# A change to a kernel

A Trainium2 kernel in raw Bass for eight cores. Each change is traced through the code before it is run; then its result is given, and at the end why.

## The inputs

From the reference program:

~~~python
kernel_name = 'mk_decoder_postln_d2_seqx_r8_d0ede3'
~~~

The reference program's inputs, by name, type and shape, before any split over the cores:

~~~text
x: float32 [16, 64, 512]
ctx_4096: float32 [16, 64, 512]
L0_attn_weight_qkv: float32 [6144, 512]
L0_attn_weight_proj: float32 [512, 4096]
L0_xattn_Wq: float32 [512, 512]
L0_xattn_bq: float32 [512]
L0_xattn_Wk: float32 [512, 512]
L0_xattn_bk: float32 [512]
L0_xattn_Wv: float32 [512, 512]
L0_xattn_bv: float32 [512]
L0_xattn_interference: float32 [16, 4, 4]
L0_xattn_amp: float32 [1]
L0_xattn_Wo: float32 [512, 512]
L0_xattn_bo: float32 [512]
L0_ffn_W_base: float32 [512, 512]
L0_ffn_b_base: float32 [512]
L0_ffn_W_router: float32 [8, 512]
L0_ffn_b_router: float32 [8]
L0_ffn_lora_A: float32 [8, 512, 16]
L0_ffn_lora_B: float32 [8, 16, 512]
L1_attn_Wq: float32 [4096, 512]
L1_attn_Wk: float32 [1024, 512]
L1_attn_Wv: float32 [1024, 512]
L1_attn_Wo: float32 [512, 4096]
L1_xattn_Wq: float32 [512, 512]
L1_xattn_bq: float32 [512]
L1_xattn_Wk: float32 [512, 128]
L1_xattn_bk: float32 [128]
L1_xattn_Wv: float32 [512, 128]
L1_xattn_bv: float32 [128]
L1_xattn_Wo: float32 [512, 512]
L1_xattn_bo: float32 [512]
L1_ffn_router_w: float32 [512, 16]
L1_ffn_router_b: float32 [16]
L1_ffn_router_bias: float32 [16]
L1_ffn_ew1: float32 [16, 512, 128]
L1_ffn_eb1: float32 [16, 128]
L1_ffn_ew2: float32 [16, 512, 128]
L1_ffn_eb2: float32 [16, 128]
L1_ffn_ew3: float32 [16, 128, 512]
L1_ffn_eb3: float32 [16, 512]
L1_ffn_sw1: float32 [512, 256]
L1_ffn_sb1: float32 [256]
L1_ffn_sw2: float32 [512, 256]
L1_ffn_sb2: float32 [256]
L1_ffn_sw3: float32 [256, 512]
L1_ffn_sb3: float32 [512]
~~~

## The kernel

This version passes the check below. Parts that the changes do not touch are left out, as marked.

~~~python
from contextlib import ExitStack
import numpy as np
import concourse.bass as bass
from concourse import mybir
F32 = mybir.dt.float32
F32R = mybir.dt.float32r
ALU = mybir.AluOpType
ACT = mybir.ActivationFunctionType
AX = mybir.AxisListType
CORES = 8
P = 128
SEQ_A, SEQ_B, DM = 16, 64, 512
BATCHES = SEQ_A // CORES
KC = DM // P
GROUPS, QPG, HD = 8, 4, 128
HEADS = GROUPS * QPG
SB = SEQ_B
KEYS = SEQ_A * SEQ_B
PAIR_KEYS = 2 * SEQ_A
PAIRS = SEQ_B // 2
QUARTERS = 4
QUARTER_PAIRS = PAIRS // QUARTERS
# ... lines 23 to 25 left out
BLOCK = 1024
# ... lines 27 to 30 left out
def wait(engine, semaphore, value):
    if value > 0:
        engine.wait_ge(semaphore, value)
# ... lines 34 to 37 left out
def bcast(ap, dim, n):
    shape = list(ap.shape)
    shape.insert(dim, n)
    return ap.unsqueeze(dim).broadcast_to(shape)
class WeightStream:
# ... lines 43 to 52 left out
    def block(self, width, used_by, split=False):
# ... lines 54 to 72 left out
    def high(self, act, n):
        m, w = self.split_at[n], self.widths[n]
        self.arrived(act, n)
        if m >= SPLIT_SLOTS:
            act.wait_ge(*self.used_by[self.split[m - SPLIT_SLOTS]])
        self.nc.scalar.copy(self.w_hi[:, m % SPLIT_SLOTS, 0:w], self.raw[:, n % RAW_SLOTS, 0:w]).then_inc(self.hi_done, 1)
    def low(self, dve, n):
        m, w = self.split_at[n], self.widths[n]
        dve.wait_ge(self.hi_done, m + 1)
        dve.tensor_tensor(self.w_lo[:, m % SPLIT_SLOTS, 0:w], self.raw[:, n % RAW_SLOTS, 0:w],
                          self.w_hi[:, m % SPLIT_SLOTS, 0:w].bitcast(F32), ALU.subtract).then_inc(self.lo_done, 1)
# ... lines 84 to 91 left out
    def columns(self, n, start, stop):
        return self.raw[:, n % RAW_SLOTS, start:stop]
class Core:
    def __init__(self, nc, ctx, d):
        self.nc, self.d = nc, d
        sb = lambda name, shape, dt=F32: ctx.enter_context(nc.sbuf_tensor(name, shape, dt))
        self.stream = WeightStream(nc, ctx, d["weights"])
        self.x = sb("x", [P, DM])
        self.xT = sb("xT", [P, KC, P])
        self.ident = sb("ident", [P, P])
        self.ctx_raw = sb("ctx_raw", [P, KC, P])
        self.bank = ctx.enter_context(nc.psum_tensor("banks", [P, 8, 512], F32))
        self.sem = lambda name: nc.alloc_semaphore(name=name)
        self.norm_semaphores = [self.sem("norm_" + name) for name in Norm.NAMES]
        self.cross_semaphores = [self.sem("cross_" + name) for name in CrossAttention.NAMES]
        self.still = sb("still", [P, P])
        self.still_set = self.sem("still_set")
        self.eps = sb("eps", [P, 1])
# ... lines 110 to 112 left out
    def project(self, pe, out, blocks, n, start=True, stop=True, source=None, chunks=range(KC), norm=None):
        x = self.xT if source is None else source
        per_block = KC // len(blocks)
        for k in chunks:
# ... lines 117 to 120 left out
            col = k % per_block * n
# ... lines 122 to 124 left out
    def busy(self, pe, b, n):
        for _ in range(n):
            pe.matmul(self.bank[:, b, 0:P], self.still[:], self.still[:], start=True, stop=True, skip_group_check=True)
    def residual(self, pe, out, start):
        return pe.matmul(out, self.ident[:], self.x[:], start=start, stop=False, skip_group_check=True)
class Norm:
    CHAIN = 6
    NAMES = ("step", "dev_done", "normed", "turned", "x_front_done", "x_back_done")
    def __init__(self, core, ctx, name, i, out_bank, turn_banks, out_done):
        self.core, self.nc, self.i = core, core.nc, i
        sb = lambda n, shape: ctx.enter_context(core.nc.sbuf_tensor(f"{name}_{n}", shape, F32))
        self.stats, self.mv = sb("stats", [P, 6]), sb("mv", [P, 2])
        self.neg_half, self.dev, self.rstd, self.newton, self.unused = [sb(n, [P, 1]) for n in ("neg_half", "dev", "rstd", "newton", "unused")]
        self.step, self.dev_done, self.normed, self.turned, self.x_front_done, self.x_back_done = core.norm_semaphores
        self.out, self.turn_banks = core.bank[:, out_bank, :], [core.bank[:, b, 0:P] for b in turn_banks]
        self.out_done = out_done
        self.rows_done, self.rows_turned = [(a, KC * (i + 1)) for a in (self.normed, self.turned)]
    def rows(self, dve):
        nc, x = self.nc, self.core.x
        dve.wait_ge(*self.out_done)
        nc.vector.bn_stats(self.stats[:], self.out).then_inc(self.step, 1)
# ... lines 146 to 154 left out
        dve.wait_ge(self.step, self.CHAIN * self.i + 5)
        nc.vector.scalar_tensor_tensor(out=self.rstd[:], in0=self.newton[:], scalar=1.5, in1=self.rstd[:],
                                       op0=ALU.add, op1=ALU.mult).then_inc(self.step, 1)
        dve.wait_ge(self.step, self.CHAIN * self.i + 6)
        for k in range(KC):
# ... lines 160 to 165 stand in the diff
        if after is not None:
            self.nc.scalar.activation(self.unused[:], self.mv[:, 1:2], after)
# ... lines 168 to 187 left out
    def __init__(self, core, ctx, name, widths, rows={}):
# ... lines 189 to 201 left out
class ColumnAttention:
    def __init__(self, core, ctx):
        self.core, self.nc = core, core.nc
        sb = lambda name, shape, dt=F32, where=ctx: where.enter_context(core.nc.sbuf_tensor(f"l0a_{name}", shape, dt))
# ... lines 206 to 208 left out
        self.prob = sb("prob", [P, QUARTERS, QUARTER_PAIRS, PAIR_KEYS])
        self.top, self.total, self.inv = [sb(n, [P, QUARTERS, QUARTER_PAIRS]) for n in ("top", "total", "inv")]
        self.oT_hi, self.oT_lo = [sb(n, [P, 2, QPG, P], F32R) for n in ("oT_hi", "oT_lo")]
        self.probT = sb("probT", [P, JS, P])
# ... lines 213 to 226 left out
        block = core.stream.block
        self.wq, self.wk = {}, {}
# ... lines 229 to 234 left out
        self.wv, self.wo = [], {}
# ... lines 236 to 241 left out
        self.last = (self.out_done, 2 * GROUPS)
    def sync(self, sp):
        core, d = self.core, self.core.d
# ... lines 245 to 257 left out
        core, bank, stream = self.core, self.core.bank, self.core.stream
# ... lines 259 to 278 left out
        def scores(q, j):
            wait(pe, self.masked, q - 1)
            for c in range(KC):
                for i in range(4):
                    pair = QUARTER_PAIRS * q + 4 * j + i
                    mm = pe.matmul(bank[i * PAIR_KEYS:(i + 1) * PAIR_KEYS, q % 2, j * P:(j + 1) * P],
                                   self.xkT[:, c, pair * PAIR_KEYS:(pair + 1) * PAIR_KEYS],
                                   self.qk[:, c, 4 * pair:4 * pair + 4, :].rearrange("p t h -> p (t h)"),
                                   start=c == 0, stop=c == KC - 1, skip_group_check=True, tile_position=(0, i * PAIR_KEYS))
            if j == 1:
                mm.then_inc(self.scores_done, 1)
# ... lines 290 to 297 left out
        def turn_probs(q):
            pe.wait_ge(self.prob_ready, q + 1)
            for j in range(2):
                mm = pe.transpose(bank[:, self.prob_bank(q), j * P:(j + 1) * P],
                                  self.prob[:, q, 4 * j:4 * j + 4, :].rearrange("p a b -> p (a b)"), core.ident[:])
            mm.then_inc(self.prob_turned, 1)
# ... lines 304 to 334 left out
        def output(g):
            pe.wait_ge(self.o_lo_done, g + 1)
            for h in range(QPG):
                if h % 2 == 0:
                    stream.ready(pe, self.wo[g][h // 2])
                w_hi, w_lo = stream.halves(self.wo[g][h // 2], h % 2 * DM, (h % 2 + 1) * DM)
                mm = three_pass(pe, bank[:, 2, :], self.oT_hi[:, g % 2, h, :], self.oT_lo[:, g % 2, h, :], w_hi, w_lo,
                                False, g == GROUPS - 1 and h == QPG - 1)
                if h % 2 == 1:
                    mm.then_inc(self.out_done, 1)
# ... lines 345 to 391 left out
        blocks = [n for pair in self.wo.values() for n in pair]
        return blocks[2:3] if g == 0 else blocks[2 * g + 1:2 * g + 3]
    def scalar(self, act):
        nc, bank, stream = self.nc, self.core.bank, self.core.stream
# ... lines 396 to 409 left out
        def exponent(q):
            act.wait_ge(self.shifted, q + 1)
            nc.scalar.activation(self.prob[:, q], self.prob[:, q], ACT.Exp, scale=float(HD) ** -0.5).then_inc(self.exp_done, 1)
# ... lines 413 to 438 left out
        nc, bank, stream = self.nc, self.core.bank, self.core.stream
# ... lines 440 to 453 left out
    def vector_softmax(self, dve):
        nc, bank = self.nc, self.core.bank
# ... lines 456 to 460 left out
        def shift(q):
            scores = bank[:, 2 + q % 2, 0:2 * P].rearrange("p (a b) -> p a b", b=PAIR_KEYS)
            dve.wait_ge(self.scores_turned, q + 1)
            nc.vector.tensor_reduce(self.top[:, q], scores, AX.X, ALU.max).then_inc(self.top_done, 1)
            dve.wait_ge(self.top_done, q + 1)
            nc.vector.tensor_tensor(self.prob[:, q], scores, bcast(self.top[:, q], 2, PAIR_KEYS), ALU.subtract).then_inc(self.shifted, 1)
# ... lines 467 to 487 left out
        nc, stream = self.nc, self.core.stream
# ... lines 489 to 496 left out
    def gpsimd(self, pool):
        nc = self.nc
        nc.gpsimd.memset(self.core.eps[:], EPS).then_inc(self.core.eps_set, 1)
        for q in range(QUARTERS):
            pool.wait_ge(self.inv_done, q + 1)
            nc.gpsimd.tensor_tensor(self.prob[:, q], self.prob[:, q], bcast(self.inv[:, q], 2, PAIR_KEYS), ALU.mult).then_inc(self.prob_ready, 1)
# ... lines 503 to 510 stand in the diff
        self.places = 0 if mixed else 4
        self.W, self.U, self.D = DM // self.unit_rows // 2, P // self.unit_rows, 8 if mixed else 16
        if mixed:
            self.D = 1
        self.scale = float(8 if mixed else 16) ** -0.5
        sb = lambda n, shape, dt=F32: ctx.enter_context(core.nc.sbuf_tensor(f"{name}_{n}", shape, dt))
        self.NV = DM if mixed else P
        self.v_rows = sb("v_rows", [P, P])
        self.KT, self.VT, self.QT = [sb(n, [P, KC, P]) for n in ("KT", "VT", "QT")]
        self.Kmask = sb("Kmask", [P, KC, 4, P])
# ... lines 521 to 527 stand in the diff
        self.biases = small["biases"][:].rearrange("p (i c) -> p i c", i=3)
        if mixed:
            self.inter, self.amp, self.same = small["inter"][:].rearrange("p (c j) -> p c j", c=KC), small["amp"], small["same"]
        else:
# ... lines 532 to 540 stand in the diff
            self.wq = [block(BLOCK, (self.q_done, 1)) for _ in range(2)]
            self.wv = [block(BLOCK, (self.v_done, 1)) for _ in range(2)]
# ... lines 543 to 545 left out
        self.wo = [block(BLOCK, (self.out_done, self.once)) for _ in range(2)]
        self.last = (self.out_done, self.once)
# ... lines 548 to 560 stand in the diff
            if k % 2 == 0:
                self.core.stream.ready(pe, blocks[k // 2])
            for f in features:
# ... lines 564 to 574 stand in the diff
            mm = self.project_turned(pe, 6, self.wv, core.ctx_raw, chunks, features)
        else:
            mm = core.project(pe, bank[:, 1, 0:self.NV], self.wv, self.NV, source=core.ctx_raw, chunks=chunks)
        if chunks[-1] == KC - 1:
            mm.then_inc(self.v_done, 1)
    def mix_keys(self, pe):
        bank = self.core.bank
# ... lines 582 to 586 left out
    def mix_values(self, pe):
        bank = self.core.bank
        pe.wait_ge(self.vT_done, self.once)
        for c in range(KC):
            mm = pe.matmul(bank[:, 6, c * P:(c + 1) * P], self.VT[:, c, :], self.mix[:, c, :], start=True, stop=True, skip_group_check=True)
        mm.then_inc(self.v_mixed, 1)
    def tensor(self, pe, norm):
        core, bank = self.core, self.core.bank
# ... lines 595 to 604 stand in the diff
                for b in range(2):
                    mm = pe.matmul(bank[b * SB:(b + 1) * SB, 2 * (w % 2) + i, 0:4 * SB],
# ... lines 607 to 630 stand in the diff
            if c is None:
                return
            pe.wait_ge(self.o_done, (self.once - 1) * KC + c + 1)
            mm = core.project(pe, bank[:, 7, :], self.wo, DM, start=False, source=self.oT, chunks=(c,))
            if c == KC - 1:
                mm.then_inc(self.out_done, 1)
# ... lines 637 to 643 stand in the diff
                pe.wait_ge(self.qT_done, h + 1)
# ... lines 645 to 651 left out
        pe.wait_ge(self.k_ready, self.once)
        scores(0)
        scores(1)
        if self.mixed:
            self.project_values(pe, (1, 2))
# ... lines 657 to 670 stand in the diff
            pe.wait_ge(self.x_biased, 2)
            core.residual(pe, bank[:, 7, :], True)
            scores(2)
            core.busy(pe, 5, 5)
# ... lines 675 to 687 stand in the diff
        act.wait_ge(*self.small.loaded)
        if self.mixed:
            act.wait_ge(self.k_mixed, self.once)
# ... lines 691 to 714 left out
    def scalar(self, act):
        nc, core, bank = self.nc, self.core, self.core.bank
        if self.mixed:
# ... lines 718 to 753 stand in the diff
        dve.wait_ge(self.k_done, self.once)
        self.add_bias(self.KT, 0, 0, range(KC)).then_inc(self.kT_done, 1)
        if not self.mixed:
            dve.wait_ge(self.v_done, self.once)
            nc.vector.tensor_tensor(self.v_rows[:], bank[:, 1, 0:P], self.v_bias[:], ALU.add).then_inc(self.v_read, 1)
    def build_mix(self, dve):
        nc, core = self.nc, self.core
        dve.wait_ge(*self.small.loaded)
        if self.mixed:
            nc.vector.tensor_scalar(self.inter, self.inter, self.amp[:, 0:1], 0.1, ALU.mult, ALU.mult).then_inc(self.mix_step, 1)
            dve.wait_ge(self.mix_step, 1)
            for c in range(KC):
# ... lines 766 to 768 left out
                nc.vector.tensor_tensor(self.mix[:, c, :], self.mix[:, c, :], core.ident[:], ALU.add).then_inc(self.mix_step, 1)
    def add_bias(self, to, b, i, chunks):
        chunks = slice(chunks[0], chunks[-1] + 1)
        return self.nc.vector.tensor_tensor(to[:, chunks], self.core.bank[:, b, :].rearrange("p (c n) -> p c n", c=KC)[:, chunks],
# ... lines 773 to 804 stand in the diff
        nc.gpsimd.memset(self.Vmask[:], 0.0).then_inc(self.zeroed, 1)
# ... lines 806 to 815 stand in the diff
        sb = lambda n, shape, dt=F32: ctx.enter_context(core.nc.sbuf_tensor(f"{name}_{n}", shape, dt))
        sem = lambda n: core.sem(f"{name}_{n}")
        self.base_bias, self.router_bias, self.inv_k = small["base_bias"], small["router_bias"], small["inv_k"]
        self.z, self.top, self.run, self.weight = [sb(n, [P, E0]) for n in ("z", "top", "run", "weight")]
# ... lines 820 to 824 left out
        block = core.stream.block
# ... lines 826 to 828 left out
        self.last = (self.out_done, 1)
    def tensor(self, pe, norm):
        core, bank, stream = self.core, self.core.bank, self.core.stream
# ... lines 832 to 839 left out
        pe.matmul(bank[:, 7, :], self.hwT[:], stream.columns(self.w_up, 0, DM), start=False, stop=True,
                  skip_group_check=True).then_inc(self.out_done, 1)
    def scalar(self, act):
        nc, bank = self.nc, self.core.bank
# ... lines 844 to 846 left out
        nc, bank = self.nc, self.core.bank
# ... lines 848 to 864 left out
        nc, core = self.nc, self.core
# ... lines 866 to 868 left out
class RowAttention:
    NQK = (QPG + 1) * P
    def __init__(self, core, ctx, before, small):
        self.core, self.nc, self.before, self.small = core, core.nc, before, small
        sb = lambda name, shape, dt=F32: ctx.enter_context(core.nc.sbuf_tensor(f"l1a_{name}", shape, dt))
# ... lines 874 to 878 left out
        self.prob = sb("prob", [P, 2, QPG, SB])
        self.top, self.total, self.inv = [sb(n, [P, 2, QPG]) for n in ("top", "total", "inv")]
        self.probT = sb("probT", [P, 2, 2, P])
# ... lines 882 to 887 left out
        block = core.stream.block
        self.wq, self.wkv, self.wo = {}, {}, {}
# ... lines 890 to 895 left out
        self.last = (self.out_done, 2 * GROUPS)
# ... lines 897 to 899 left out
    def tensor(self, pe, cross, norm):
        core, bank, stream = self.core, self.core.bank, self.core.stream
        def project(g):
# ... lines 903 to 906 left out
            for k in range(KC):
# ... lines 908 to 911 left out
                for h in range(QPG):
                    col = k % 2 * DM + h * HD
# ... lines 914 to 918 left out
            for k in range(KC):
                col = k * 2 * HD
# ... lines 921 to 925 left out
        def scores(g):
            pe.wait_ge(self.rope_done, g + 1)
            wait(pe, self.shifted, g)
            pe.matmul(bank[:, 4, 0:QPG * SB].rearrange("p (h n) -> p h n", h=QPG), self.ident_r[:], bcast(self.mask_r[:], 1, QPG),
                      start=True, stop=False, skip_group_check=True)
            for h in range(QPG):
                for b in range(2):
                    mm = pe.matmul(bank[b * SB:(b + 1) * SB, 4, h * SB:(h + 1) * SB],
                                   self.qkT[:, g % 2, h * P + b * SB:h * P + (b + 1) * SB],
                                   self.qkT[:, g % 2, QPG * P + b * SB:QPG * P + (b + 1) * SB],
                                   start=False, stop=h == QPG - 1, skip_group_check=True)
            mm.then_inc(self.scores_done, 1)
        def turn_probs(g):
            pe.wait_ge(self.prob_ready, g + 1)
            wait(pe, self.probT_done, g)
            for j in range(2):
                mm = pe.transpose(bank[:, 5, j * P:(j + 1) * P], self.prob[:, g % 2, 2 * j:2 * j + 2, :].rearrange("p a b -> p (a b)"),
                                  core.ident[:])
            mm.then_inc(self.prob_turned, 1)
        def attend(g):
# ... lines 946 to 956 left out
        def output(g, halves=range(2)):
            pe.wait_ge(self.o_lo_done, g + 1)
            for half in halves:
                stream.ready(pe, self.wo[g][half])
                for h in (2 * half, 2 * half + 1):
                    w_hi, w_lo = stream.halves(self.wo[g][half], h % 2 * DM, (h % 2 + 1) * DM)
                    mm = three_pass(pe, bank[:, 7, :], self.oT_hi[:, g % 2, h, :], self.oT_lo[:, g % 2, h, :], w_hi, w_lo,
                                    False, g == GROUPS - 1 and h == QPG - 1)
                mm.then_inc(self.out_done, 1)
# ... lines 966 to 992 stand in the diff
            act.wait_ge(self.rope_read, g + 1)
            wait(act, self.av_done, 2 * (g - 2))
# ... lines 995 to 998 left out
        def read_attended(g):
            act.wait_ge(self.av_done, 2 * (g + 1))
            wait(act, self.out_done, 2 * (g - 1))
            nc.scalar.copy(*self.attended(self.oT_hi, g)).then_inc(self.o_hi_done, 1)
        act.wait_ge(*self.small.loaded)
        nc.scalar.copy(self.mask_r[:], self.small["mask"][:])
# ... lines 1005 to 1022 stand in the diff
    def vector(self, dve, cross):
        nc, bank, stream = self.nc, self.core.bank, self.core.stream
# ... lines 1025 to 1033 left out
        def low_attended(g):
            dve.wait_ge(self.o_hi_done, g + 1)
            to, src = self.attended(self.oT_lo, g)
            nc.vector.tensor_tensor(to, src, self.attended(self.oT_hi, g)[0].bitcast(F32), ALU.subtract).then_inc(self.o_lo_done, 1)
        dve.wait_ge(*self.small.loaded)
# ... lines 1039 to 1045 stand in the diff
            nc.vector.tensor_reduce(self.top[:, g % 2], scores, AX.X, ALU.max).then_inc(self.top_done, 1)
            dve.wait_ge(self.top_done, g + 1)
            wait(dve, self.prob_turned, g - 1)
            nc.vector.tensor_tensor(self.prob[:, g % 2], scores, bcast(self.top[:, g % 2], 2, SB), ALU.subtract).then_inc(self.shifted, 1)
            dve.wait_ge(self.exp_done, g + 1)
            nc.vector.tensor_reduce(self.total[:, g % 2], self.prob[:, g % 2], AX.X, ALU.add).then_inc(self.total_done, 1)
# ... lines 1052 to 1057 stand in the diff
                rope(g + 2)
        low_attended(GROUPS - 1)
# ... lines 1060 to 1073 left out
class RoutedExperts:
    STEPS = 1 + E1 // QUAD
    def __init__(self, core, ctx, name, before, small):
        self.core, self.nc, self.before, self.small = core, core.nc, before, small
        sb = lambda n, shape, dt=F32: ctx.enter_context(core.nc.sbuf_tensor(f"{name}_{n}", shape, dt))
# ... lines 1079 to 1091 left out
        block = core.stream.block
        self.wr = [block(KC * P, (self.r_done, 1))]
        self.w12, self.w3 = {}, {}
# ... lines 1095 to 1099 left out
        self.last = (self.y_done, self.STEPS)
        self.GATE_STEPS = 22
    def columns(self, s):
        return (slice(0, 2 * P), 2 * P) if s == 0 else (slice(2 * P + (s - 1) * DM, 2 * P + s * DM), DM)
    def tensor(self, pe, norm):
        core, bank, stream = self.core, self.core.bank, self.core.stream
# ... lines 1106 to 1119 left out
        def output(s):
            pe.wait_ge(self.hT_lo_done, s + 1)
            n = self.columns(s)[1] // P
            for e in range(n):
                if e % 2 == 0:
                    stream.ready(pe, self.w3[s][e // 2])
                hT = [a[:, s % 2, e * P:(e + 1) * P] for a in (self.hT_hi, self.hT_lo)]
                mm = three_pass(pe, bank[:, 7, :], *hT, *stream.halves(self.w3[s][e // 2], e % 2 * DM, (e % 2 + 1) * DM),
                                False, s == self.STEPS - 1 and e == n - 1)
            mm.then_inc(self.y_done, 1)
# ... lines 1130 to 1148 left out
        nc, bank, stream = self.nc, self.core.bank, self.core.stream
# ... lines 1150 to 1163 left out
    def vector(self, dve):
        nc, bank = self.nc, self.core.bank
# ... lines 1166 to 1178 left out
        def biased(s):
            col, n = self.columns(s)
            h1, h2 = (bank[:, 0, 0:n], bank[:, 0, n:2 * n]) if s == 0 else (bank[:, s % 2, :], bank[:, 2 + s % 2, :])
            dve.wait_ge(self.h_done, 2 * s + 2)
            wait(dve, self.hid_done, s - 1)
            nc.vector.tensor_tensor(self.a1[:, s % 2, 0:n], h1, self.b1[:, col], ALU.add).then_inc(self.a1_done, 1)
            nc.vector.tensor_tensor(self.a2[:, s % 2, 0:n], h2, self.b2[:, col], ALU.add).then_inc(self.a2_done, 1)
        def product(s):
# ... lines 1187 to 1193 left out
            for e in range(QUAD):
                h, expert = slice(e * P, (e + 1) * P), QUAD * (s - 1) + e
                ins = nc.vector.scalar_tensor_tensor(out=self.hid[:, s % 2, h], in0=self.a1[:, s % 2, h],
# ... lines 1197 to 1206 stand in the diff
        grouped = lambda a: a[:].rearrange("p (g i) -> p g i", g=G1)
        dve.wait_ge(*self.small.loaded)
# ... lines 1209 to 1224 left out
        biased(0)
        product(0)
# ... lines 1227 to 1236 stand in the diff
        pool.wait_ge(*self.small.loaded)
        pool.wait_ge(*norm_before.rows_turned)
        nc.gpsimd.tensor_tensor(core.x[:], core.x[:], self.sb3[:], ALU.add).then_inc(self.x_biased, 1)
def build(nc, d, out):
    with ExitStack() as ctx:
        core = Core(nc, ctx, d)
        cross_widths = {"biases": 3 * KC, "row_mask": 4, "bo": DM}
        small_x0 = Constants(core, ctx, "x0", {**cross_widths, "inter": KC * 4, "amp": 1, "same": 32})
        mix = ctx.enter_context(nc.sbuf_tensor("x0_mix", [P, KC, P], F32))
# ... lines 1246 to 1253 left out
        with ExitStack() as c1:
            cross0 = CrossAttention(core, c1, "x0", True, attn0.last, small_x0, mix)
# ... lines 1256 to 1263 left out
        norm_a1 = Norm(core, ctx, "norm_a1", 3, 7, (3, 5, 6, 0), attn1.last)
# ... lines 1265 to 1269 left out
        stream = core.stream
        with nc.Block() as block:
# ... lines 1272 to 1285 left out
                sp.dma_start(out, core.x[:]).then_inc(stored, 16)
                sp.wait_ge(stored, 16)
# ... lines 1288 to 1295 stand in the diff
                ffn0.tensor(pe, norm_x0)
# ... lines 1297 to 1306 left out
            def _(act):
# ... lines 1308 to 1313 left out
                ffn0.scalar(act)
# ... lines 1315 to 1320 stand in the diff
                for b in range(2):
# ... lines 1322 to 1367 left out
def out_blocks(w, g):
    heads = [w[:, (QPG * g + h) * HD:(QPG * g + h + 1) * HD].T for h in range(QPG)]
    return [side(heads[0], heads[1]), side(heads[2], heads[3])]
def _weight_blocks(n):
    blocks = []
# ... lines 1373 to 1386 left out
    blocks = []
# ... lines 1388 to 1390 left out
    low, router = n[f + "lora_A"].transpose(1, 0, 2).reshape(DM, P), np.repeat(n[f + "W_router"].T, R0, axis=1)
# ... lines 1392 to 1424 left out
    inv = 1.0 / 500000.0 ** (np.arange(0, HD, 2, dtype=np.float32) / HD)
    wavelen = 2.0 * np.pi / inv
    low, high = 1024 / 1.0, 1024 / 4.0
# ... lines 1428 to 1493 left out
~~~

## The check

Each version is built for the chip and then run in the instruction-level simulator with its race detector on. The run must end, and the outputs must be finite and agree with the reference within bounds. A version can fail by a data race, a semaphore race, a deadlock, NaN or inf, wrong values, a read of memory that it has not written, or a refusal by the build. The simulator fills memory that was never written with NaN and refuses most reads of bytes that still belong to an earlier tile.

## Change 1, to the kernel above

~~~diff
--- before.py
+++ after.py
@@ -160,6 +160,8 @@
             part = slice(k * P, (k + 1) * P)
             nc.vector.tensor_scalar(x[:, part], self.out[:, part], self.mv[:, 0:1], self.rstd[:, 0:1],
                                     ALU.subtract, ALU.mult).then_inc(self.normed, 1)
+    def prepare(self, act):
+        self.nc.scalar.activation(self.unused[:], self.core.eps[:], ACT.Sqrt)
     def root(self, act, after=None):
         act.wait_ge(self.step, self.CHAIN * self.i + 2)
         self.nc.scalar.activation(self.dev[:], self.mv[:, 1:2], ACT.Sqrt, bias=self.core.eps[:]).then_inc(self.dev_done, 1)
@@ -503,8 +505,8 @@
 class CrossAttention:
     NAMES = ("mix_step", "k_done", "v_done", "q_done", "v_read", "kT_done", "vT_done", "qT_done", "k_mixed", "v_mixed", "q_mixed", "k_ready",
              "q_front_ready", "q_back_ready", "zeroed", "v_masked", "scores_done", "top_done", "shifted", "exp_done", "total_done",
-             "inv_done", "prob_ready", "prob_turned", "probT_ready", "av_done", "o_done", "out_done",
-             "x_biased")
+             "inv_done", "prob_ready", "last_ready", "prob_turned", "probT_ready", "av_done", "o_done", "out_done",
+             "x_biased", "q_begun")
     def __init__(self, core, ctx, name, mixed, before, small, mix=None):
         self.core, self.nc, self.mixed, self.before, self.small, self.mix = core, core.nc, mixed, before, small, mix
         self.unit_rows, self.q_bank = (32, 1) if mixed else (64, 2)
@@ -521,7 +523,7 @@
         self.Qmix = sb("Qmix", [P, KC, P]) if mixed else None
         self.Vmask = sb("Vmask", [P, 2, 2 * DM + 5 * self.D])
         self.prob = sb("prob", [P, 4, 8, SB])
-        self.probT = sb("probT", [P, 2, 4, P])
+        self.probT = sb("probT", [P, 3, 4, P])
         self.top, self.total, self.inv = [sb(n, [P, 4, 8]) for n in ("top", "total", "inv")]
         self.oT = sb("oT", [P, KC, P])
         self.row_mask, self.bo = small["row_mask"], small["bo"]
@@ -532,9 +534,9 @@
             self.v_bias = small["v_bias"]
         (self.mix_step, self.k_done, self.v_done, self.q_done, self.v_read, self.kT_done, self.vT_done, self.qT_done, self.k_mixed, self.v_mixed,
          self.q_mixed, self.k_ready, self.q_front_ready, self.q_back_ready, self.zeroed, self.v_masked, self.scores_done, self.top_done, self.shifted,
-         self.exp_done, self.total_done, self.inv_done, self.prob_ready, self.prob_turned, self.probT_ready, self.av_done,
-         self.o_done, self.out_done, self.x_biased) = core.cross_semaphores
-        self.once, self.past = (1, 0) if mixed else (2, DM // 32 // 2)
+         self.exp_done, self.total_done, self.inv_done, self.prob_ready, self.last_ready, self.prob_turned, self.probT_ready, self.av_done,
+         self.o_done, self.out_done, self.x_biased, self.q_begun) = core.cross_semaphores
+        self.once, self.past, self.steps_past = (1, 0, 0) if mixed else (2, DM // 32 // 2, DM // 32 // 2 + 1)
         block = core.stream.block
         self.wk = [block(BLOCK, (self.k_done, self.once)) for _ in range(2)]
         if mixed:
@@ -548,13 +550,18 @@
     def unit(self, w, i):
         c, u = divmod(2 * w + i, self.U)
         return slice(u * self.unit_rows, (u + 1) * self.unit_rows), c
+    def step(self, s):
+        return (s, (0, 1)) if s < self.W - 1 else (self.W - 1, (s - self.W + 1,))
+    def heads(self, a, s):
+        w, units = self.step(s)
+        return a[:, w % 4, 4 * units[0]:4 * units[-1] + 4]
     def completes(self, w):
         return w * 2 // self.U if w >= 0 and (w + 1) * 2 % self.U == 0 else None
     def read_scores(self, w):
         return self.core.bank[:, 2 * (w % 2):2 * (w % 2) + 2, 0:4 * SB].rearrange("p i (u k) -> p i u k", u=4)
     def attended(self, c):
         return self.core.bank[:, 6 - c % 2, 0:P]
-    def project_turned(self, pe, b, blocks, source, chunks=range(KC), features=range(KC), norm=None):
+    def project_turned(self, pe, b, blocks, source, chunks=range(KC), features=range(KC), norm=None, first=None):
         for k in chunks:
             if norm is not None:
                 norm.ready(pe, k)
@@ -564,11 +571,15 @@
                 col = k % 2 * DM + f * P
                 mm = pe.matmul(self.core.bank[:, b, f * P:(f + 1) * P], self.core.stream.columns(blocks[k // 2], col, col + P),
                                source[:, k, :], start=k == 0 and f == 0, stop=k == KC - 1, skip_group_check=True)
+                if k == KC - 1 and f == first:
+                    mm.then_inc(self.q_begun, 1)
         return mm
-    def project_keys(self, pe):
+    def project_keys(self, pe, chunks=range(KC)):
         core = self.core
         pe.wait_ge(core.ctx_loaded, 16)
-        self.project_turned(pe, 0, self.wk, core.ctx_raw).then_inc(self.k_done, 1)
+        mm = self.project_turned(pe, 0, self.wk, core.ctx_raw, chunks)
+        if chunks[-1] == KC - 1:
+            mm.then_inc(self.k_done, 1)
     def project_values(self, pe, chunks=range(KC), features=range(KC)):
         core, bank = self.core, self.core.bank
         if self.mixed:
@@ -595,10 +606,10 @@
         queries = self.Qmix if self.mixed else self.QT
         pP = bank[:, 4, :]
         def scores(w):
-            wait(pe, self.shifted, self.past + w - 1)
+            wait(pe, self.shifted, self.steps_past + w - 1)
             if self.mixed and w in (0, 4):
                 pe.wait_ge(self.q_back_ready if w else self.q_front_ready, 1)
-            if not self.mixed and w < 2:
+            if not self.mixed and w < 3:
                 pe.wait_ge(self.qT_done, w + 3)
             for i in range(2):
                 r, c = self.unit(w, i)
@@ -607,24 +618,29 @@
                                    queries[r, c, b * SB:(b + 1) * SB], self.Kmask[r, c, :, b * SB:(b + 1) * SB],
                                    start=True, stop=True, skip_group_check=True, tile_position=(r.start, b * SB))
             mm.then_inc(self.scores_done, 1)
-        def turn_probs(w):
-            pe.wait_ge(self.prob_ready, self.past + w + 1)
-            wait(pe, self.probT_ready, self.past + w)
-            for i in range(4):
+        def turn_probs(s):
+            w, units = self.step(s)
+            if s < self.W:
+                pe.wait_ge(self.prob_ready, self.past + s + 1)
+            else:
+                pe.wait_ge(self.last_ready, self.once)
+            wait(pe, self.probT_ready, self.steps_past + w)
+            for i in range(2 * units[0], 2 * units[-1] + 2):
                 mm = pe.transpose(pP[:, i * P:(i + 1) * P], self.prob[:, w % 4, 2 * i:2 * i + 2, :].rearrange("p a b -> p (a b)"), core.ident[:])
             mm.then_inc(self.prob_turned, 1)
-        def attend(w):
-            pe.wait_ge(self.probT_ready, self.past + w + 1)
-            if w == 0:
+        def attend(s):
+            w, units = self.step(s)
+            pe.wait_ge(self.probT_ready, self.steps_past + s + 1)
+            if s == 0:
                 pe.wait_ge(self.v_masked, 2 * self.once)
             for b in range(2):
                 for pair in range(2):
-                    for i in range(2):
+                    for i in units:
                         r, c = self.unit(w, i)
                         wait(pe, self.o_done, (self.once - 1) * KC + c - 1)
                         col = pair * DM + c * P
                         mm = pe.matmul(self.attended(c)[r, b * SB:(b + 1) * SB], self.Vmask[:, b, col + r.start:col + r.stop],
-                                       self.probT[:, w % 2, 2 * i + pair, b * SB:(b + 1) * SB],
+                                       self.probT[:, w % 3, 2 * i + pair, b * SB:(b + 1) * SB],
                                        start=pair == 0, stop=pair == 1, skip_group_check=True, tile_position=(0, r.start))
             mm.then_inc(self.av_done, 1)
         def output(c):
@@ -637,7 +653,7 @@
         self.project_turned(pe, self.q_bank, self.wq, core.xT, (0, 1), norm=norm)
         if self.mixed:
             self.mix_keys(pe)
-        self.project_turned(pe, self.q_bank, self.wq, core.xT, (2, 3), norm=norm).then_inc(self.q_done, 1)
+        self.project_turned(pe, self.q_bank, self.wq, core.xT, (2, 3), norm=norm, first=1 if self.mixed else 0).then_inc(self.q_done, 1)
         if self.mixed:
             self.project_values(pe, (0,), (0, 1))
             for h in range(2):
@@ -657,14 +673,17 @@
             scores(2)
             self.project_values(pe, (3,))
             scores(3)
+            turn_probs(0)
             self.mix_values(pe)
-            turn_probs(0)
             pe.wait_ge(self.x_biased, 1)
             core.residual(pe, bank[:, 7, :], True)
             scores(4)
             turn_probs(1)
+            core.busy(pe, 5, 1)
             scores(5)
+            core.busy(pe, 5, 1)
             turn_probs(2)
+            core.busy(pe, 5, 2)
             attend(0)
             attend(1)
         else:
@@ -675,13 +694,19 @@
             scores(3)
             turn_probs(0)
             core.busy(pe, 5, 2)
-        for w in range(3 if self.mixed else 1, self.W):
-            attend(w - 1)
+        last = self.W - 1
+        for w in range(3 if self.mixed else 1, last):
             if w + 3 < self.W:
                 scores(w + 3)
+            attend(w - 1)
             turn_probs(w)
             output(0 if self.mixed and w == 3 else self.completes(w - 1))
-        attend(self.W - 1)
+        turn_probs(last)
+        turn_probs(last + 1)
+        attend(last - 1)
+        attend(last)
+        attend(last + 1)
+        output(self.completes(last - 1))
         output(KC - 1)
     def scalar_keys(self, act):
         nc, bank, stream = self.nc, self.core.bank, self.core.stream
@@ -718,36 +743,47 @@
             self.scalar_keys(act)
             act.wait_ge(self.q_mixed, 2)
             nc.scalar.copy(self.Qmix[:, 2:4, :].rearrange("p c n -> p (c n)"), bank[:, 5, 0:2 * P]).then_inc(self.q_back_ready, 1)
-        def read_probT(w):
-            act.wait_ge(self.prob_turned, self.past + w + 1)
-            wait(act, self.av_done, self.past + w - 1)
-            nc.scalar.copy(self.probT[:, w % 2].rearrange("p i n -> p (i n)"), bank[:, 4, :]).then_inc(self.probT_ready, 1)
-        def exponent(w):
-            act.wait_ge(self.shifted, self.past + w + 1)
-            nc.scalar.activation(self.prob[:, w % 4], self.prob[:, w % 4], ACT.Exp, scale=self.scale).then_inc(self.exp_done, 1)
-        def read_attended(w):
-            c = self.completes(w)
-            if c is not None:
-                act.wait_ge(self.av_done, self.past + w + 1)
+        def read_probT(s):
+            w, units = self.step(s)
+            turned = slice(2 * units[0], 2 * units[-1] + 2)
+            act.wait_ge(self.prob_turned, self.steps_past + s + 1)
+            wait(act, self.av_done, self.steps_past + w - 2)
+            nc.scalar.copy(self.probT[:, w % 3, turned], bank[:, 4, :].rearrange("p (i n) -> p i n", i=4)[:, turned]).then_inc(self.probT_ready, 1)
+        def exponent(s):
+            act.wait_ge(self.shifted, self.steps_past + s + 1)
+            nc.scalar.activation(self.heads(self.prob, s), self.heads(self.prob, s), ACT.Exp, scale=self.scale).then_inc(self.exp_done, 1)
+        def read_attended(s):
+            c = self.completes(self.step(s)[0])
+            if s >= 0 and c is not None:
+                act.wait_ge(self.av_done, self.steps_past + s + 1)
                 nc.scalar.copy(self.oT[:, c, :], self.attended(c)).then_inc(self.o_done, 1)
+        last = self.W - 1
         exponent(0)
+        exponent(1)
         if self.mixed:
             act.wait_ge(self.v_done, 1)
             for c in range(KC):
                 ins = nc.scalar.activation(self.VT[:, c, :], bank[:, 6, c * P:(c + 1) * P], ACT.Identity, bias=self.biases[:, 1, c:c + 1])
             ins.then_inc(self.vT_done, 1)
-        exponent(1)
-        for w in range(self.W):
+        for w in range(last):
+            sooner = self.mixed and w in (1, 2)
             if not (self.mixed and w == 2):
                 read_attended(w - 1)
+            if sooner:
+                exponent(w + 2)
             read_probT(w)
             if self.mixed and w == 2:
                 read_attended(1)
-            if w + 2 < self.W:
+            if w + 2 <= last and not sooner:
                 exponent(w + 2)
+            if w + 2 == last:
+                exponent(last + 1)
             if self.mixed and w < 2:
                 self.scalar_values(act, w)
-        read_attended(self.W - 1)
+        read_probT(last)
+        read_probT(last + 1)
+        read_attended(last - 1)
+        read_attended(last + 1)
     def vector_context(self, dve):
         nc, bank = self.nc, self.core.bank
         dve.wait_ge(*self.small.loaded)
@@ -773,32 +809,46 @@
                                             bcast(self.biases[:, i, chunks], 2, P), ALU.add)
     def vector(self, dve):
         nc, core, bank = self.nc, self.core, self.core.bank
+        dve.wait_ge(self.q_begun, self.once)
+        self.add_bias(self.QT, self.q_bank, 2, (0, 1) if self.mixed else (0,)).then_inc(self.qT_done, 1)
         dve.wait_ge(self.q_done, self.once)
-        self.add_bias(self.QT, self.q_bank, 2, (0, 1)).then_inc(self.qT_done, 1)
+        if not self.mixed:
+            self.add_bias(self.QT, self.q_bank, 2, (1,)).then_inc(self.qT_done, 1)
         self.add_bias(self.QT, self.q_bank, 2, (2, 3)).then_inc(self.qT_done, 1)
         if self.mixed:
             dve.wait_ge(self.q_mixed, 1)
             nc.vector.tensor_copy(self.Qmix[:, 0:2, :].rearrange("p c n -> p (c n)"), bank[:, 4, 0:2 * P]).then_inc(self.q_front_ready, 1)
-        def soften(ahead, behind):
-            if ahead is not None:
-                scores = self.read_scores(ahead)
-                top = self.top[:, ahead % 4].rearrange("p (i u) -> p i u", i=2)
-                prob = self.prob[:, ahead % 4].rearrange("p (i u) k -> p i u k", i=2)
-                dve.wait_ge(self.scores_done, self.past + ahead + 1)
-                nc.vector.tensor_reduce(top, scores, AX.X, ALU.max).then_inc(self.top_done, 1)
-            if behind is not None:
-                dve.wait_ge(self.exp_done, self.past + behind + 1)
-                nc.vector.tensor_reduce(self.total[:, behind % 4], self.prob[:, behind % 4], AX.X, ALU.add).then_inc(self.total_done, 1)
-            if behind is not None:
-                dve.wait_ge(self.total_done, self.past + behind + 1)
-                wait(dve, self.prob_ready, self.past + behind - 3)
-                nc.vector.reciprocal(self.inv[:, behind % 4], self.total[:, behind % 4]).then_inc(self.inv_done, 1)
-            if ahead is not None:
-                dve.wait_ge(self.top_done, self.past + ahead + 1)
-                wait(dve, self.prob_turned, self.past + ahead - 3)
-                nc.vector.tensor_tensor(prob, scores, bcast(top, 3, SB), ALU.subtract).then_inc(self.shifted, 1)
-        for w in range(self.W + 1):
-            soften(w if w < self.W else None, w - 1 if w > 0 else None)
+        def find_top(w):
+            top = self.top[:, w % 4].rearrange("p (i u) -> p i u", i=2)
+            dve.wait_ge(self.scores_done, self.past + w + 1)
+            nc.vector.tensor_reduce(top, self.read_scores(w), AX.X, ALU.max).then_inc(self.top_done, 1)
+        def shift(s):
+            w, units = self.step(s)
+            i = slice(units[0], units[-1] + 1)
+            top = self.top[:, w % 4].rearrange("p (i u) -> p i u", i=2)[:, i]
+            prob = self.prob[:, w % 4].rearrange("p (i u) k -> p i u k", i=2)[:, i]
+            dve.wait_ge(self.top_done, self.past + w + 1)
+            wait(dve, self.prob_turned, self.steps_past + w - 3)
+            nc.vector.tensor_tensor(prob, self.read_scores(w)[:, i], bcast(top, 3, SB), ALU.subtract).then_inc(self.shifted, 1)
+        def take_total(s):
+            w = self.step(s)[0]
+            dve.wait_ge(self.exp_done, self.steps_past + s + 1)
+            nc.vector.tensor_reduce(self.heads(self.total, s), self.heads(self.prob, s), AX.X, ALU.add).then_inc(self.total_done, 1)
+            dve.wait_ge(self.total_done, self.steps_past + s + 1)
+            wait(dve, self.prob_ready, self.past + w - 3)
+            nc.vector.reciprocal(self.heads(self.inv, s), self.heads(self.total, s)).then_inc(self.inv_done, 1)
+        last = self.W - 1
+        for w in range(self.W):
+            find_top(w)
+            if w > 0:
+                take_total(w - 1)
+            shift(w)
+        shift(last + 1)
+        take_total(last)
+        take_total(last + 1)
+        dve.wait_ge(self.inv_done, self.steps_past + last + 2)
+        prob, inv = self.heads(self.prob, last + 1), self.heads(self.inv, last + 1)
+        nc.vector.tensor_tensor(prob, prob, bcast(inv, 2, SB), ALU.mult).then_inc(self.last_ready, 1)
     def gpsimd(self, pool, norm_before):
         nc, core, stream = self.nc, self.core, self.core.stream
         pool.wait_ge(*self.before)
@@ -806,10 +856,10 @@
         pool.wait_ge(*self.small.loaded)
         pool.wait_ge(*norm_before.rows_turned)
         nc.gpsimd.tensor_tensor(core.x[:], core.x[:], self.bo[:], ALU.add).then_inc(self.x_biased, 1)
-        for w in range(self.W):
-            pool.wait_ge(self.inv_done, self.past + w + 1)
-            nc.gpsimd.tensor_tensor(self.prob[:, w % 4], self.prob[:, w % 4], bcast(self.inv[:, w % 4], 2, SB),
-                                    ALU.mult).then_inc(self.prob_ready, 1)
+        for s in range(self.W):
+            prob, inv = self.heads(self.prob, s), self.heads(self.inv, s)
+            pool.wait_ge(self.inv_done, self.steps_past + s + 1)
+            nc.gpsimd.tensor_tensor(prob, prob, bcast(inv, 2, SB), ALU.mult).then_inc(self.prob_ready, 1)
 class LowRankExperts:
     def __init__(self, core, ctx, name, before, small):
         self.core, self.nc, self.before, self.small = core, core.nc, before, small
@@ -966,27 +1016,30 @@
         project(0)
         project(1)
         pe.wait_ge(self.mask_rounded, 1)
-        for g in range(GROUPS):
+        last = GROUPS - 1
+        for g in range(last):
             scores(g)
             if g + 2 < GROUPS:
                 project(g + 2)
-            elif g + 2 == GROUPS:
+            else:
                 pe.wait_ge(self.rope_read, GROUPS)
                 pe.wait_ge(self.v_done, GROUPS)
                 cross.project_keys(pe)
+                scores(last)
             if g == 0:
                 core.residual(pe, bank[:, 7, :], True)
             else:
                 output(g - 1, [0])
-            if g == GROUPS - 1:
-                output(g - 1, [1])
-                cross.project_values(pe)
             turn_probs(g)
-            if 1 <= g < GROUPS - 1:
+            if g > 0:
                 output(g - 1, [1])
             attend(g)
-        core.busy(pe, 6, 5)
-        output(GROUPS - 1)
+        cross.project_values(pe)
+        turn_probs(last)
+        output(last - 1, [0])
+        attend(last)
+        output(last - 1, [1])
+        output(last)
     def scalar(self, act, cross):
         nc, bank, stream = self.nc, self.core.bank, self.core.stream
         def read_v(g):
@@ -1005,18 +1058,29 @@
         nc.scalar.copy(self.ident_r[:], self.core.ident[:]).then_inc(self.mask_rounded, 1)
         read_v(0)
         read_v(1)
-        for g in range(GROUPS):
-            if g > 0:
-                read_attended(g - 1)
+        def exponent(g):
             act.wait_ge(self.shifted, g + 1)
             nc.scalar.activation(self.prob[:, g % 2], self.prob[:, g % 2], ACT.Exp, scale=float(HD) ** -0.5).then_inc(self.exp_done, 1)
-            for n in self.wo[g]:
-                stream.high(act, n)
+        def read_probT(g):
             act.wait_ge(self.prob_turned, g + 1)
             wait(act, self.av_done, 2 * (g - 1))
             nc.scalar.copy(self.probT[:, g % 2].rearrange("p j n -> p (j n)"), bank[:, 5, 0:2 * P]).then_inc(self.probT_done, 1)
+        last = GROUPS - 1
+        for g in range(last):
+            if g > 0:
+                read_attended(g - 1)
+            exponent(g)
+            for n in self.wo[g]:
+                stream.high(act, n)
+            if g == last - 1:
+                exponent(last)
+            read_probT(g)
             if g + 2 < GROUPS:
                 read_v(g + 2)
+        read_attended(last - 1)
+        stream.high(act, self.wo[last][0])
+        read_probT(last)
+        stream.high(act, self.wo[last][1])
         read_attended(GROUPS - 1)
     def attended(self, oT, g):
         return oT[:, g % 2].rearrange("p (j o) n -> p o j n", o=2), self.core.bank[:, 2:4, 0:2 * P].rearrange("p o (j n) -> p o j n", j=2)
@@ -1039,7 +1103,7 @@
         rope(0)
         rope(1)
         for g in range(GROUPS):
-            if g > 0:
+            if 0 < g < GROUPS - 1:
                 low_attended(g - 1)
             scores = bank[:, 4, 0:QPG * SB].rearrange("p (h n) -> p h n", h=QPG)
             dve.wait_ge(self.scores_done, g + 1)
@@ -1052,6 +1116,8 @@
             dve.wait_ge(self.total_done, g + 1)
             wait(dve, self.prob_ready, g - 1)
             nc.vector.reciprocal(self.inv[:, g % 2], self.total[:, g % 2]).then_inc(self.inv_done, 1)
+            if g == GROUPS - 1:
+                low_attended(g - 1)
             for n in self.wo[g]:
                 stream.low(dve, n)
             if g + 2 < GROUPS:
@@ -1197,10 +1263,11 @@
                                                      scalar=self.gate[:, expert:expert + 1], in1=self.a2[:, s % 2, h],
                                                      op0=ALU.mult, op1=ALU.mult)
             ins.then_inc(self.hid_done, 1)
+        def low_weights(s):
+            for block in self.w3[s]:
+                self.core.stream.low(dve, block)
         def low_hidden(s):
             n = self.columns(s)[1]
-            for block in self.w3[s]:
-                self.core.stream.low(dve, block)
             dve.wait_ge(self.hT_hi_done, s + 1)
             nc.vector.tensor_tensor(self.hT_lo[:, s % 2, 0:n], bank[:, 4 + s % 2, 0:n], self.hT_hi[:, s % 2, 0:n].bitcast(F32),
                                     ALU.subtract).then_inc(self.hT_lo_done, 1)
@@ -1227,10 +1294,16 @@
         ranks(self.masked[:], E1, self.rank[:])
         link(nc.vector.scalar_tensor_tensor(out=self.gate[:], in0=self.rank[:], scalar=1.5, in1=self.score[:],
                                             op0=ALU.is_lt, op1=ALU.mult))
+        low_weights(0)
         low_hidden(0)
+        last = self.STEPS - 1
         for s in range(1, self.STEPS):
-            biased(s)
+            if s < last:
+                biased(s)
             product(s)
+            low_weights(s)
+            if s + 1 == last:
+                biased(last)
             low_hidden(s)
     def gpsimd(self, pool, norm_before):
         nc, core = self.nc, self.core
@@ -1288,8 +1361,9 @@
             @block.tensor
             def _(pe):
                 attn0.tensor(pe)
-                cross0.project_keys(pe)
+                cross0.project_keys(pe, (0, 1, 2))
                 norm_a0.turn(pe, (0, 1))
+                cross0.project_keys(pe, (3,))
                 cross0.tensor(pe, norm_a0)
                 core.busy(pe, 0, 9)
                 norm_x0.turn(pe, (0, 1))
@@ -1315,6 +1389,7 @@
                 norm_f0.root(act, ACT.Exp)
                 norm_f0.front(act)
                 attn1.scalar(act, cross1)
+                norm_a1.prepare(act)
                 cross1.scalar_keys(act)
                 norm_a1.root(act, ACT.Exp)
                 norm_a1.front(act)
~~~

### Trace

1. Hunks in order.
- Norm: `prepare`, an ACT Sqrt from `eps` into `unused`.
- CrossAttention: new semaphores `last_ready` and `q_begun`; `probT` grows from 2 to 3 slots; `steps_past`, `step` and `heads` are added.
- `project_turned` increments `q_begun` at k=3, f=`first`; `project_keys` takes chunks.
- PE: scores, turns and attends are restated in steps, with turn/attend order moved.
- ACT and DVE: exponent, total and shift are split by steps. `q_begun` gates the first QT read. DVE does the last multiplication.
- GpSimd: W steps of `prob` times `inv`.
- RowAttention: the last group is reordered on PE, ACT and DVE.
- RoutedExperts: `low_weights` is split out and `biased(last)` comes earlier.
- build: keys split around `norm_a0.turn`, plus `norm_a1.prepare`.

2. Semaphore order. `last_ready` follows `prob_ready` and `q_begun` closes both NAMES and the unpacking, so names match handles. The mixed layer has W=8, last=7. `step(7)` = (7,(0,)) and `step(8)` = (7,(1,)), giving nine steps; `steps_past` = 512//32//2+1 = 9. `prob_ready` stays at eight, so `past` = 8 is right for it. Totals agree.

3. Mixed ACT and PE, by hand. ACT: exponents 0 and 1; w=0 gives 2, w=1 gives 3, w=2 gives 4, w=3 gives 5, w=4 gives 6, w=5 gives 7 and 8: nine. PE turns 0 to 2, then 3 to 6 in the loop, then 7 and 8: nine. Attends: 0, 1, then 2 to 5, then 6, 7, 8: nine. Can PE stall at `turn_probs(0)` ahead of `mix_values`? It needs `prob_ready` 1, from shift(0), exponent(0), total(0) and GpSimd step 0, none of which needs `v_mixed`. `exponent(4)` at w=2 needs scores(4), issued before turn 1. No cycle appears there.

4. Second layer: W=4, `completes(w)` = w. PE attends 0 and 1 in the loop, turns 3 and 4, then attends 2, 3, 4. Attend 3 writes c=3 and waits `o_done` 4+2, met by `read_attended(1)` at w=2. Outputs 0, 1, 2, 3 each run once. ACT copies oT for 0, 1, 2 and finally `read_attended(4)` for 3. `read_attended(-1)` is stopped by `s >= 0`.

5. Slots. `read_probT(s)` writes `probT[w % 3]` after `av_done` reaches `steps_past + w - 2`, which is attend w-3. `shift` reuses `prob[w % 4]` after `prob_turned` for w-4. `reciprocal` reuses `inv` after `prob_ready` for w-4. For the last step DVE multiplies heads 4:8 while GpSimd multiplies heads 0:4; the bytes differ. Slices agree: `[P,4,SB]` by a broadcast `[P,4]`. `bank[:, 4, :]` viewed as (i n) with i=4 matches `probT[:, w % 3, turned]`.

6. `q_begun`. The loop issues, for k=3, f=0,1,2,3 into `bank[:, b, f * P:(f + 1) * P]`, and `mm.then_inc(self.q_begun, 1)` sits on f=`first`. In the mixed layer first=1, q_bank=1. DVE now does `dve.wait_ge(self.q_begun, self.once)` and immediately `add_bias(self.QT, self.q_bank, 2, (0, 1))`, reading bank 1 columns 0:256 on 128 partitions. Are the bytes complete? Yes: matmuls complete in program order, so f=0 and f=1 have landed.

7. Is the bank free of PE? No: f=2 and f=3 of k=3 still write bank 1 columns 256:512 on all four quadrants, and nothing makes them wait for DVE or DVE for them. Formerly `dve.wait_ge(self.q_done, self.once)` stood before this read and covered all four features. The Trainium skill's PSUM page says a TensorE write and a VectorE read of one bank and quadrant at once raise a collision even at disjoint columns, and that guarding goes by bank, not address. The second layer repeats it: first=0 in bank 2, with f=1,2,3 still to write.

8. `scores(1)` of the second layer writes banks 2 and 3, columns 0:256, after `qT_done` 4. That now means chunks 0 and 1 only; the third increment covers columns 256:512 of bank 2. Under the old code 4 covered every chunk. So PE writes and the DVE read of chunks 2 and 3 share bank 2 with disjoint columns and no order between them.

9. Bank 4 at the tail. `turn_probs(8)` waits `probT_ready` `steps_past + 7`, the same value as `turn_probs(7)`, so it does not wait for `read_probT(7)`. ACT reads columns 0:256 of bank 4 while PE may transpose into 256:512. `last_ready` depends on later DVE work, not on ACT's copy. This is another unordered pair on one bank.

10. RowAttention tail. Before `exponent(7)` ACT needs `shifted` 8; PE issues `scores(last)` at g=6 after the keys, and DVE needs `prob_turned` 6 only. `read_attended(6)` follows `attend(6)`; `high(wo[7][1])` comes after `read_probT(7)`, which lets `attend(7)` and `output(6,[1])` proceed. The slot counts and weight order are left out, so weight arrival cannot be settled.

11. RoutedExperts: `biased(last)` waits `h_done` ahead of `low_hidden(last-1)`. PE's order is left out; no verdict rests on it. `project_keys` in two parts keeps start only at k=0, f=0 and increments `k_done` only on chunk 3; `norm_a0`'s turn banks are left out. `prepare` reads `eps`, which earlier roots already use as bias, and rewrites only `unused`.

12. Weighing. Counts, slots and shapes close. What remains open is bank sharing between engines at three places. The first met is cross0's query bias: DVE reads bank 1 while the f=2 and f=3 matmuls to the same bank have no ordering against it. Byte ranges are disjoint, so a checker that only compares bytes would let it through; one that guards banks reports it. The forecast is a PSUM bank race there.

Verdict before the run: it fails with a data race (chance of passing: 39 in 100).

### Result

The version failed with a data race.

~~~text
PsumBankConflict: PSUM bank conflict (core 0): DVE READ(banks) and the earlier PE WRITE(banks) both use PSUM bank 1, partitions 0-31, and nothing orders them: the earlier instruction is PE instruction #684 and engine DVE is only synchronized with PE instructions through #682.
Prior Instruction I-1188 :  PE Matmult out=[dt.float32@banks_set+896:[[4096, 128], [1, 128]]] in=[dt.float32@xT_set+384:[[512, 128], [1, 128]], dt.float32@w_raw_set+3968:[[11264, 128], [1, 128]]] start_tensor_calc=False stop_tensor_calc=True tile_size=(128, 128) tile_position=(0, 0)  update:S[cross_q_done]++1
Current Instruction I-3185 : DVE TensorTensor wait:S[cross_q_begun]>=1 out=[dt.float32@x0_QT_set:[[512, 128], [1, 256]]] in=[dt.float32@banks_set+512:[[4096, 128], [1, 256]], dt.float32@x0_biases_set+8:[[12, 128], [1, 2], [0, 128]]] op=AluOpType.add  update:S[cross_qT_done]++1
~~~

## Trying a fix

Trace step 7 found this: DVE's wait on `cross_q_begun` covers PE only through #682, the f=1 matmul, while #684, the f=3 matmul carrying `cross_q_done`, still writes bank 1. The repair waits for `q_done` first. Steps 8 and 9 name the same slip in banks 2 and 4; both are mended.

~~~diff
--- before.py
+++ after.py
@@ -611,5 +611,5 @@
                 pe.wait_ge(self.q_back_ready if w else self.q_front_ready, 1)
             if not self.mixed and w < 3:
-                pe.wait_ge(self.qT_done, w + 3)
+                pe.wait_ge(self.qT_done, 3 if w == 0 else 5)
             for i in range(2):
                 r, c = self.unit(w, i)
@@ -625,5 +625,5 @@
             else:
                 pe.wait_ge(self.last_ready, self.once)
-            wait(pe, self.probT_ready, self.steps_past + w)
+            wait(pe, self.probT_ready, self.steps_past + s)
             for i in range(2 * units[0], 2 * units[-1] + 2):
                 mm = pe.transpose(pP[:, i * P:(i + 1) * P], self.prob[:, w % 4, 2 * i:2 * i + 2, :].rearrange("p a b -> p (a b)"), core.ident[:])
@@ -654,5 +654,5 @@
         if self.mixed:
             self.mix_keys(pe)
-        self.project_turned(pe, self.q_bank, self.wq, core.xT, (2, 3), norm=norm, first=1 if self.mixed else 0).then_inc(self.q_done, 1)
+        self.project_turned(pe, self.q_bank, self.wq, core.xT, (2, 3), norm=norm).then_inc(self.q_done, 1)
         if self.mixed:
             self.project_values(pe, (0,), (0, 1))
@@ -810,7 +810,6 @@
     def vector(self, dve):
         nc, core, bank = self.nc, self.core, self.core.bank
-        dve.wait_ge(self.q_begun, self.once)
+        dve.wait_ge(self.q_done, self.once)
         self.add_bias(self.QT, self.q_bank, 2, (0, 1) if self.mixed else (0,)).then_inc(self.qT_done, 1)
-        dve.wait_ge(self.q_done, self.once)
         if not self.mixed:
             self.add_bias(self.QT, self.q_bank, 2, (1,)).then_inc(self.qT_done, 1)
~~~

Every query read now follows the last query matmul. `scores(1)` waits for all five `qT_done` increments, so bank 2 is free, and the last turn waits for ACT's previous copy of bank 4. That copy needs only attends already issued before the tail, so no cycle arises. The remaining risk is a hidden fault on left-out lines: weight slots in the row attention tail, or PE's order behind the earlier `biased(last)`. Chance of passing: 77 in 100.

The patched version failed with a data race.

~~~text
RaceCondition: Single-core race (core 0)
WRITE(norm_a1_unused) without proper synchronization with prior op WRITE(norm_a1_unused) which is Activation instruction #194, but this WRITE is only synchronized with Activation instructions through #193.
Prior Instruction I-2843 : ACT Activation out=[dt.float32@norm_a1_unused_set:[[1, 128], [1, 1]]] in=[dt.float32@eps_set:[[1, 128], [1, 1]], 0, 1, 0] func=ActivationFunctionType.Sqrt 
Current Instruction I-2852 : ACT Activation out=[dt.float32@norm_a1_unused_set:[[1, 128], [1, 1]]] in=[dt.float32@norm_a1_mv_set+1:[[2, 128], [1, 1]], 0, 1, 0] func=ActivationFunctionType.Exp 
~~~

### A second try, on top of the first

The run shows the first fault gone; the bank conflict is not reported again, and a second fault that it hid now shows. Both instructions are on ACT. Prior Activation #194, I-2843, is the Sqrt over `eps` in `prepare`, a method added by the change and called by `norm_a1.prepare(act)`. Current I-2852 is the Exp that `norm_a1.root(act, ACT.Exp)` issues at its end. Both write `self.unused`, so `norm_a1_unused` takes two writes. The Sqrt increments no semaphore, and the waits before the Exp cover ACT only through #193. Queue order alone does not order the two writes for the detector. The repair can supply a wait, an explicit drain or a separate destination. A count on `step` would upset the `CHAIN` arithmetic, so `prepare` gets its own one-column tile on `Core`. It is called once in the printed lines, so that tile is written once.

~~~diff
--- before.py
+++ after.py
@@ -108,4 +108,5 @@
         self.still_set = self.sem("still_set")
         self.eps = sb("eps", [P, 1])
+        self.prepared = sb("prepared", [P, 1])
         self.eps_set = self.sem("eps_set")
         self.ident_loaded = self.sem("ident_loaded")
@@ -162,5 +163,5 @@
                                     ALU.subtract, ALU.mult).then_inc(self.normed, 1)
     def prepare(self, act):
-        self.nc.scalar.activation(self.unused[:], self.core.eps[:], ACT.Sqrt)
+        self.nc.scalar.activation(self.core.prepared[:], self.core.eps[:], ACT.Sqrt)
     def root(self, act, after=None):
         act.wait_ge(self.step, self.CHAIN * self.i + 2)
~~~

With its own destination the early Sqrt shares no written bytes with the Exp, and `norm_a1_unused` is written once. The Sqrt's read of `eps` was not reported in the last run. The new tile needs one fp32 per partition, so SBUF space is a small risk. The larger one is a further hidden fault in the second cross attention or in the routed experts, where PE's lines are left out. Chance of passing: 77 in 100.

The patched version passed the check.

The run confirms that no fault is left that the check reports; the patched version was not run on a chip. The patch cures both reported faults. It gives up the early query reads: nothing increments `q_begun` now. The two waits for steps 8 and 9 were tested only together with the rest, so neither is proven alone. "The remaining risk is a hidden fault on left-out lines" was false: the second fault lay in the printed `prepare` and `root`. "That copy needs only attends already issued before the tail" left out the copy's wait for `prob_turned`; the turn issued just before supplies that count, so there is still no cycle.

## Why change 1 failed

The rule is the bank rule of the Trainium skill's PSUM page: two engines on one bank and quadrant need an order, even at disjoint columns. Before the change, DVE's wait for `q_done` stood ahead of every query read and covered all four features.

The second fault has another rule: the detector wants a semaphore between two writes of the same bytes even when both are on ACT, unless another synchronization already orders them. Before the change, `unused` of `norm_a1` had one writer in the printed lines, the activation under `if after is not None:` in `root`. The new `prepare` added a writer with no increment.

The first fault puts a chip at risk too: that page reports `PSUM_COLLISION` and wrong reads when the accesses overlap in time. For the second fault no such risk is shown: no printed line reads `unused` or `prepared`, so the separate tile is shown only to satisfy the check. Not run on a chip.

The trace in hindsight. The forecast was right. Steps 6 and 7 decided it, with the rule taken by bank and not by bytes. The recounted numbers hold: nine steps in the mixed layer, `steps_past` 9, `past` 8, the `o_done` target 4+2.

The result settles the doubt in step 12: this checker guards banks. No message reports the pairs in steps 8 and 9. The patched version orders both: `scores(1)` of the second layer waits for `qT_done` 5, and `turn_probs` waits for `probT_ready` by `s`.

Step 11 looked at `prepare` and noted that it rewrites only `unused`, but did not set that write against the one at the end of `root`. That was the second fault, hidden in the first run. It makes the sentence in step 12 false that only bank sharing at three places remains open. Steps 10 and 11 partly rested on left-out lines and left those points open; the patched version passed with the printed reorderings there in place.

To carry over. When a semaphore is moved from the last matmul of a group to an earlier one so that VectorE can start sooner, list the group's remaining matmuls and check that none of them writes a PSUM bank and quadrant being read, whatever its columns, unless something else orders it against the read. When an instruction is added only for its side effect, check who else writes its throwaway output, on the same engine too.
